# A change to a kernel

A Trainium2 kernel in Tile. Each change is traced through the code before it is run; then its result is given, and at the end why.

## The inputs

The reference program's inputs, by name, type and shape:

~~~text
x: float32 [16, 256, 256]
itok_B_0_6: int32 [16]
L0_cond_down_w: float32 [8, 256, 128]
L0_cond_down_b: float32 [8, 128]
L0_cond_up_w: float32 [8, 128, 256]
L0_cond_up_b: float32 [8, 256]
L0_cond_ln_g: float32 [8, 256]
L0_cond_ln_b: float32 [8, 256]
L0_ffn_gate_w: float32 [256, 8]
L0_ffn_gate_b: float32 [8]
L0_ffn_sh_w1: float32 [256, 1024]
L0_ffn_sh_b1: float32 [1024]
L0_ffn_sh_w2: float32 [1024, 256]
L0_ffn_sh_b2: float32 [256]
L0_ffn_ew1: float32 [8, 256, 1024]
L0_ffn_eb1: float32 [8, 1024]
L0_ffn_ew2: float32 [8, 1024, 256]
L0_ffn_eb2: float32 [8, 256]
~~~

## The kernel

This version passes the check below. Parts that the changes do not touch are left out, as marked.

~~~python
from contextlib import ExitStack
import concourse.bass as bass
import concourse.tile as tile
from concourse import mybir
from concourse.bass import ds
from concourse.masks import make_identity
from concourse._compat import with_exitstack
F32 = mybir.dt.float32
F16 = mybir.dt.float16
BF16 = mybir.dt.bfloat16
I32 = mybir.dt.int32
AF = mybir.ActivationFunctionType
ALU = mybir.AluOpType
AX = mybir.AxisListType
PSUM = bass.MemoryType.PSUM
DRAM = bass.MemoryType.DRAM
P = 128
NB = 16
S = 256
D = 256
FF = 1024
E = 8
NT = NB * S
NTILE = NT // P
NC = FF // P
KC = D // P
BLK = 256
NBLK = (2 * NT + E * (BLK - 1)) // BLK
NDYN = NBLK - E
NV = E * NT + NDYN * BLK
NBUF = 3
GRPS = (4, 4, 4, 4, 4, 4, 4, 4)
G0 = tuple(sum(GRPS[:g]) for g in range(len(GRPS) + 1))
TG = 1024
FILL = [(0, 0, 0, 0)] * 5 + [(1, 2, 2, 2)] * 12 + [(2, 2, 2, 2)] * 3
P0_AT = 9
N_ACT = 8
N_TAB = 4
MANUAL = ('SP',)
SCAT = 2
MID = (1, 3, 5)
O_W1 = 0
O_W2 = 2 * KC * FF
WCOLS = O_W2 + 2 * NC * D
TAILF = 11 + D
EXP_MASK = 0x7F800000
S_BITS = float((127 + 14 + 127) << 23)
R_BITS = float(14 << 23)
LN_EPS = 1e-5
RSQRT_SEED = float(0x5F3759DF)
# ... lines 51 to 66 left out
):
    nc = tc.nc
    keep = ctx.enter_context(tc.tile_pool(name="keep", bufs=1))
    hp = ctx.enter_context(tc.tile_pool(name="hp", bufs=2))
    dp = ctx.enter_context(tc.tile_pool(name="dp", bufs=1, space=DRAM))
    ps_a = ctx.enter_context(tc.tile_pool(name="ps_a", bufs=3, space=PSUM))
    ps_y = ctx.enter_context(tc.tile_pool(name="ps_y", bufs=2, space=PSUM))
    ps_t = ctx.enter_context(tc.tile_pool(name="ps_t", bufs=3, space=PSUM))
    scr = dp.tile([E, P, WCOLS], F16, tag="scr", name="scr")
    scrt = dp.tile([E, P, TAILF], F32, tag="scrt", name="scrt")
    xrow = dp.tile([NT, 2 * D], F16, tag="xrow", name="xrow")
    idx = dp.tile([NV, 1], I32, tag="idx", name="idx")
    yrow = dp.tile([2 * NT + NV, D], F32, tag="yrow", name="yrow")
    def const(shape, dt, name):
        return keep.tile(shape, dt, tag=name, name=name)
    base = const([P, NTILE, D], F32, "base")
    xlnT = const([P, NB, 2, KC, S], F16, "xlnT")
    wsh = const([P, WCOLS], F16, "wsh")
    tsh = const([P, 11], F32, "tsh")
    L = const([P, NTILE, E], F32, "L")
    oh = const([P, 2, NTILE, E], F32, "oh")
    m1 = const([P, NTILE], F32, "m1")
# ... lines 89 to 92 left out
    def pow2_scales(m, s_bits, r_bits):
        n = m.shape[1]
        e = hp.tile([P, n], I32, tag=f"p2e{n}", name=f"p2e{n}")
        nc.vector.tensor_scalar(m, m, 1e-18, None, ALU.max)
        nc.vector.tensor_scalar(e, m.bitcast(I32), EXP_MASK, None, ALU.bitwise_and)
        nc.vector.tensor_scalar(s_bits.bitcast(I32), e, -1.0, S_BITS, ALU.mult, ALU.add)
        nc.vector.tensor_scalar(r_bits.bitcast(I32), e, R_BITS, None, ALU.subtract)
    def allmax(dst, src):
        nc.gpsimd.partition_all_reduce(dst, src, P, bass.bass_isa.ReduceOp.max)
# ... lines 102 to 114 left out
    def x_scales():
        nc.vector.tensor_reduce(amx0[:, 0:1], gb_t[:, 0:16], AX.X, ALU.max, apply_absolute_value=True)
        nc.vector.tensor_reduce(amx0[:, 1:2], gb_t[:, 16:32], AX.X, ALU.max, apply_absolute_value=True)
        nc.vector.tensor_reduce(amx0[:, 2:3], gw32, AX.XY, ALU.max, apply_absolute_value=True)
        allmax(amx, amx0)
        nc.vector.tensor_tensor(hbound, amx[:, 0:1], amx[:, 1:2], ALU.add)
        nc.vector.tensor_scalar(hbound, hbound, 256.0, None, ALU.mult)
        nc.vector.tensor_scalar(mx[:, 0:1], amx[:, 0:1], 16.0, amx[:, 1:2], ALU.mult, ALU.add)
        nc.vector.tensor_copy(mx[:, 1:2], amx[:, 2:3])
        pow2_scales(mx, sx, rx)
        nc.vector.tensor_tensor(rlog, rx[:, 0:1], rx[:, 1:2], ALU.mult)
        nc.vector.tensor_scalar(gw[:, 0], gw32, sx[:, 1:2], None, ALU.mult)
        nc.vector.scalar_tensor_tensor(
            gw[:, 1], gw32, sx[:, 1:2], gw[:, 0], ALU.mult, ALU.subtract
        )
    pooled = []
    def anchor(ins):
        pooled[:] = [getattr(ins, "ins", ins)]
    def rsqrt(pool, r, var):
        V = nc.vector
        t = pool.tile([P, 2], F32, tag="rs_t", name="rs_t")
        a = pool.tile([P, 2], F32, tag="rs_a", name="rs_a")
        ri = r.bitcast(I32)
        V.tensor_scalar(a, var, LN_EPS, None, ALU.add)
        V.tensor_scalar(ri, a.bitcast(I32), 1, None, ALU.logical_shift_right)
        V.tensor_scalar(ri, ri, -1.0, RSQRT_SEED, ALU.mult, ALU.add)
        for _ in range(3):
            V.scalar_tensor_tensor(t, r, -0.5, r, ALU.mult, ALU.mult)
            V.tensor_tensor(t, t, a, ALU.mult)
            V.scalar_tensor_tensor(r, t, 1.5, r, ALU.add, ALU.mult)
    mhalf = const([P, 2], F32, "mhalf")
    nc.gpsimd.memset(mhalf, -0.5)
    half = const([P, 2], F32, "half")
    nc.gpsimd.memset(half, 0.5)
    warm = const([P, 2], F32, "warm")
    def mlp_steps(xin, w, tail, evac, act_hi=False):
        hh = hp.tile([P, 2, NC, BLK], F16, tag="hh", name="hh")
        w1 = w[:, O_W1 : O_W1 + 2 * KC * FF].rearrange("p (l k f) -> p l k f", l=2, k=KC)
        w2 = w[:, O_W2 : O_W2 + 2 * NC * D].rearrange("p (l c d) -> p l c d", l=2, c=NC)
        st = {}
        def g1(c):
            if c % 4 == 0:
                st["h"] = hp.tile([P, 4, BLK], F32, tag="h32", name="h32")
            h32 = st["h"]
            pa = ps_a.tile([P, BLK], F32, tag="pa", name="pa")
            seq = [(wl, xl, k) for k in range(KC) for wl, xl in ((0, 0), (0, 1), (1, 0))]
            for i, (wl, xl, k) in enumerate(seq):
                nc.tensor.matmul(
                    pa,
                    w1[:, wl, k, c * P : (c + 1) * P],
                    xin[:, xl, k, :],
                    start=i == 0,
                    stop=i == len(seq) - 1,
                )
            nc.scalar.activation(
                h32[:, c % 4, :],
                pa,
                AF.Gelu_apprx_tanh,
                bias=tail[:, c : c + 1],
                scale=tail[:, 8:9],
            )
            if c % 4 == 3:
                hi = hh[:, 0, c - 3 : c + 1, :]
                if act_hi:
                    nc.scalar.activation(hi, h32, AF.Copy, scale=tail[:, 9:10])
                else:
                    nc.vector.tensor_scalar(hi, h32, tail[:, 9:10], None, ALU.mult)
                later.append(
                    lambda: nc.vector.scalar_tensor_tensor(
                        hh[:, 1, c - 3 : c + 1, :], h32, tail[:, 9:10], hi,
                        ALU.mult, ALU.subtract,
                    )
                )
        def g2(c):
            if c == 0:
                st["py"] = ps_y.tile([P, 2, D], F32, tag="py", name="py")
            py = st["py"]
            t = c // 4
            seq = [
                (hl, wl, k)
                for k in range((c % 4) * 2, (c % 4) * 2 + 2)
                for hl, wl in ((0, 0), (0, 1), (1, 0))
            ]
            for i, (hl, wl, k) in enumerate(seq):
                mm = nc.tensor.matmul(
                    py[:, t, :],
                    hh[:, hl, k, t * P : (t + 1) * P],
                    w2[:, wl, k, :],
                    start=c % 4 == 0 and i == 0,
                    stop=c % 4 == 3 and i == len(seq) - 1,
                )
                last_mm[:] = [getattr(mm, "ins", mm)]
            if c == 7:
                later.append(lambda: evac(py))
        return g1, g2
# ... lines 210 to 212 left out
    def settle(n):
        for f in later[:n]:
            f()
        del later[:n]
    def unit_steps(unit):
# ... lines 218 to 220 left out
        for c in range(NC):
# ... lines 222 to 225 left out
            if prev is not None:
# ... lines 227 to 229 left out
                if c == NC - 1:
                    settle(9)
                yield
    def run_unit(unit):
        for _ in unit_steps(unit):
            pass
    def flush():
        g2 = pend.pop()
        settle(9)
        for c in range(NC):
            g2(c)
        settle(9)
    def shared_unit(b, act_hi=False):
        def evac(py):
            dst = base[:, 2 * b : 2 * b + 2, :]
            nc.vector.scalar_tensor_tensor(dst, py, tsh[:, 10:11], dst, ALU.mult, ALU.add)
        return mlp_steps(xlnT[:, b], wsh, tsh, evac, act_hi)
    wst = []
    def alloc_wst(pool):
        i = len(wst)
        wst.append(pool.tile([P, WCOLS], F16, tag=f"wst{i}", name=f"wst{i}", bufs=1))
    def prep_half(e, h):
        n = 2056 - 8 * h
        t = wp.tile([P, 2056], F32, tag="wf", name="wf", bufs=2)
        nc.sync.dma_start(t[:, 0:n], ew[e, :, h * 2056 : h * 2056 + n])
        return t
    def prep_load(e):
        return [prep_half(e, h) for h in range(2)]
    class Prep:
        def __init__(self, e, wf):
            self.e, self.wf = e, wf
            self.m0 = wp.tile([P, 3], F32, tag="m0", name="m0")
            self.m = wp.tile([P, 3], F32, tag="m", name="m")
            self.sc = wp.tile([P, 3], F32, tag="sc", name="sc")
            self.rc = wp.tile([P, 3], F32, tag="rc", name="rc")
            self.tl = wp.tile([P, 11], F32, tag="tl", name="tl")
        def square(self, h):
            o = 2 * h
            jk = wp.tile([P, 2048], BF16, tag="jk", name="jk", bufs=1)
            nc.scalar.activation(
                jk, self.wf[h][:, 0:2048], AF.Square, accum_out=self.m0[:, o : o + 1]
            )
        def bmax(self):
            nc.vector.tensor_reduce(
                self.m0[:, 1:2], self.wf[0][:, 2048:2056], AX.X, ALU.max,
                apply_absolute_value=True,
            )
        def root(self, h):
            m0, o = self.m0, 2 * h
            nc.gpsimd.tensor_tensor(m0[:, o : o + 1], m0[:, o : o + 1], half[:, 0:1], ALU.pow)
        def reduce(self, lo, hi):
            allmax(self.m[:, lo:hi], self.m0[:, lo:hi])
        def hscale(self):
            m = self.m
            nc.vector.tensor_scalar(m[:, 1:2], m[:, 0:1], hbound, m[:, 1:2], ALU.mult, ALU.add)
        def scales(self, lo, hi):
            pow2_scales(self.m[:, lo:hi], self.sc[:, lo:hi], self.rc[:, lo:hi])
        def tail1(self, tl):
            nc.vector.tensor_copy(tl[:, 0:8], self.wf[0][:, 2048:2056])
            nc.vector.tensor_tensor(tl[:, 8:9], rx[:, 0:1], self.rc[:, 0:1], ALU.mult)
            nc.vector.tensor_copy(tl[:, 9:10], self.sc[:, 1:2])
        def tail2(self, tl):
            rc = self.rc
            nc.vector.tensor_tensor(tl[:, 10:11], rc[:, 1:2], rc[:, 2:3], ALU.mult)
# ... lines 294 to 309 left out
        def weights(self):
            return wsh if self.e == E else wst[self.e % NBUF]
        def hi(self, h):
            w, o = self.weights(), (O_W1, O_W2)[h]
            nc.scalar.activation(
                w[:, o : o + 2048], self.wf[h][:, 0:2048], AF.Copy,
                scale=self.sc[:, 2 * h : 2 * h + 1],
            )
        def lo(self, h):
            w, o = self.weights(), (O_W1, O_W2)[h]
            nc.vector.scalar_tensor_tensor(
                w[:, o + 2048 : o + 4096], self.wf[h][:, 0:2048],
                self.sc[:, 2 * h : 2 * h + 1], w[:, o : o + 2048], ALU.mult, ALU.subtract,
            )
        def split_steps(self):
            e, tail = self.e, tst[self.e % NBUF]
            nc.vector.tensor_copy(tail[:, 0:11], self.tl)
            nc.sync.dma_start(tail[:, 11 : 11 + D], eb2[e : e + 1, :].partition_broadcast(P))
            for h in range(2):
                self.hi(h)
                yield
                self.lo(h)
                yield
        def steps(self):
            yield from self.scale_steps()
            yield from self.split_steps()
    def run(steps):
        for _ in steps:
            pass
    def store_split(e):
        for o in (O_W1, O_W2):
            nc.sync.dma_start(scr[e, :, o : o + 4096], wst[e % NBUF][:, o : o + 4096])
        nc.sync.dma_start(scrt[e], tst[e % NBUF])
    def adapter_load(ap, b, early=None):
        xt = ap.tile([P, 2, D], F32, tag="xt", name="xt", bufs=5)
        nc.sync.dma_start(xt, x[b * S : (b + 1) * S, :].rearrange("(t p) d -> p t d", p=P))
        xTt = ap.tile([P, KC, S], F32, tag="xTt", name="xTt", bufs=3)
        nc.sync.dma_start(xTt, xT[b])
        if early is not None:
            early()
        pid = nc.sync.value_load(ids_sb[0:1, b : b + 1], min_val=0, max_val=7)
        wa = ap.tile([P, 513], F32, tag="wa", name="wa", bufs=3)
        nc.sync.dma_start(wa, adp[ds(pid, 1)].rearrange("o p f -> (o p) f"))
        rw = ap.tile([P, 3, D], F32, tag="rw", name="rw", bufs=4)
        nc.sync.dma_start(
            rw.rearrange("p r d -> p (r d)"), rows[ds(pid, 1), :].partition_broadcast(P)
        )
        return xt, xTt, wa, rw
    def adapter_x(ap, loaded):
        y, xTt, wa, rw = loaded
        anchor(nc.gpsimd.tensor_tensor(y, y, rw[:, 0:1, :].broadcast_to([P, 2, D]), ALU.add))
        return y, xTt, wa, rw
    def adapter_z(ap, loaded):
        y, xTt, wa, rw = loaded
        pz = ps_t.tile([P, S], F32, tag="pt", name="pz")
        for k in range(KC):
            nc.tensor.matmul(
                pz, wa[:, k * P : (k + 1) * P], xTt[:, k, :], start=k == 0, stop=k == KC - 1
            )
        zT = ap.tile([P, S], F32, tag="zT", name="zT")
        nc.scalar.activation(zT, pz, AF.Relu, bias=wa[:, 512:513])
        return zT
    def adapter_up(loaded, zT):
        wa = loaded[2]
        py = ps_t.tile([P, 2, D], F32, tag="pt", name="pya")
        for t in range(2):
            nc.tensor.matmul(
                py[:, t, :], zT[:, t * P : (t + 1) * P], wa[:, 256:512], start=True, stop=True
            )
        return py
    def adapter_stats(ap, loaded, py):
        y, xTt, wa, rw = loaded
        nc.vector.tensor_tensor(y, py, y, ALU.add)
        st = ap.tile([P, 2, 6], F32, tag="st", name="st")
        mv = ap.tile([P, 2, 2], F32, tag="mv", name="mv")
        for t in range(2):
            nc.vector.bn_stats(st[:, t, :], y[:, t, :])
        for t in range(2):
            nc.vector.bn_aggr(mv[:, t, :], st[:, t, :])
        rstd = ap.tile([P, 2], F32, tag="rstd", name="rstd")
        rsqrt(ap, rstd, mv[:, :, 1])
        return rw, y, mv, rstd
    def adapter_ln(ap, b, st):
        rw, y, mv, rstd = st
        xn = base[:, 2 * b : 2 * b + 2, :]
        for t in range(2):
            nc.vector.scalar_tensor_tensor(
                y[:, t, :], y[:, t, :], mv[:, t, 0:1], rw[:, 1, :], ALU.subtract, ALU.mult
            )
        for t in range(2):
            nc.vector.scalar_tensor_tensor(
                xn[:, t, :], y[:, t, :], rstd[:, t : t + 1], rw[:, 2, :], ALU.mult, ALU.add
            )
        hl = ap.tile([P, 2, 2, D], F16, tag="hl", name="hl")
        nc.scalar.activation(hl[:, :, 0, :], xn, AF.Copy, scale=sx[:, 0:1])
        return xn, hl
    def adapter_lo(b, st):
        xn, hl = st
        nc.vector.scalar_tensor_tensor(
            hl[:, :, 1, :], xn, sx[:, 0:1], hl[:, :, 0, :], ALU.mult, ALU.subtract
        )
        nc.sync.dma_start(
            xrow[b * S : (b + 1) * S, :].rearrange("(t p) f -> p t f", p=P),
            hl.rearrange("p t l d -> p t (l d)"),
        )
    def adapter_T(b, st):
        hl = st[1]
        pt = ps_t.tile([P, 2, KC, S], F16, tag="pt", name="ptx")
        for t in range(2):
            for l in range(2):
                for k in range(KC):
                    nc.tensor.transpose(
                        pt[:, l, k, t * P : (t + 1) * P],
                        hl[:, t, l, k * P : (k + 1) * P],
                        ident,
                    )
        nc.scalar.activation(xlnT[:, b], pt, AF.Copy)
    def gate(b):
        pg = ps_t.tile([P, 2, E], F32, tag="pt", name="pg")
        for t in range(2):
            tok = slice(t * P, (t + 1) * P)
            seq = [(xl, wl, k) for k in range(KC) for xl, wl in ((0, 0), (0, 1), (1, 0))]
            for i, (xl, wl, k) in enumerate(seq):
                nc.tensor.matmul(
                    pg[:, t, :], xlnT[:, b, xl, k, tok], gw[:, wl, k, :],
                    start=i == 0, stop=i == len(seq) - 1,
                )
        nc.vector.scalar_tensor_tensor(
            L[:, 2 * b : 2 * b + 2, :], pg, rlog,
            gateb_b.unsqueeze(1).broadcast_to([P, 2, E]), ALU.mult, ALU.add,
        )
    def iota_f(n, name, base=0, step=1, cm=0, dt=F32):
        ti = const([P, n], I32, name + "_i")
        nc.gpsimd.iota(ti, pattern=[[step, n]], base=base, channel_multiplier=cm)
        if dt is I32:
            return ti
        tf = const([P, n], dt, name)
        nc.vector.tensor_copy(tf, ti)
        return tf
    rev8 = iota_f(E, "rev8", base=E, step=-1)
    vbase = iota_f(E, "vbase", step=NT)
    iota128 = iota_f(P, "iota128", dt=F16)
# ... lines 452 to 456 left out
    nc.vector.memset(ones, 1.0)
    mc = const([P, len(GRPS) + 1, E], F16, "mc")
    nc.vector.memset(mc[:, 0, :], 0.0)
    def route_top(rp, g):
        V = nc.vector
        j0, GRP = G0[g], GRPS[g]
        TJ = [P, GRP, E]
        js = slice(j0, j0 + GRP)
        rev_b = rev8.unsqueeze(1).broadcast_to(TJ)
        def rt(shape, dt, name):
            return rp.tile(shape, dt, tag=name, name=name)
        def first_max(src, m, o):
            i = rt([P, GRP], F32, "imax")
            t = rt(TJ, F32, "fm")
            V.tensor_reduce(m, src, AX.X, ALU.max)
            V.tensor_tensor(t, src, m.unsqueeze(2).broadcast_to(TJ), ALU.is_ge)
            V.tensor_tensor(t, t, rev_b, ALU.mult)
            V.tensor_reduce(i, t, AX.X, ALU.max)
            V.tensor_tensor(o, rev_b, i.unsqueeze(2).broadcast_to(TJ), ALU.is_equal)
        Lg = L[:, js, :]
        first_max(Lg, m1[:, js], oh[:, 0, js, :])
        L2 = rt(TJ, F32, "L2")
        V.scalar_tensor_tensor(L2, oh[:, 0, js, :], -3.0e38, Lg, ALU.mult, ALU.add)
        m2 = rt([P, GRP], F32, "m2")
        first_max(L2, m2, oh[:, 1, js, :])
        M = rt(TJ, F16, "M")
        V.tensor_tensor(M, oh[:, 0, js, :], oh[:, 1, js, :], ALU.add)
        ms = rt([P, E], F32, "ms")
        V.tensor_reduce(ms, M.rearrange("p j e -> p e j"), AX.X, ALU.add)
        V.tensor_tensor(mc[:, g + 1, :], mc[:, g, :], ms, ALU.add)
        return M
    def route_slots(rp, g, M):
        V = nc.vector
        j0, GRP = G0[g], GRPS[g]
        TJ = [P, GRP, E]
        js = slice(j0, j0 + GRP)
        def rt(shape, dt, name):
            return rp.tile(shape, dt, tag=name, name=name)
        pr = ps_t.tile(TJ, F32, tag="pt", name="pr")
        nc.tensor.matmul(pr, ltri, M, start=True, stop=False)
        for j in range(GRP - 1):
            n = GRP - 1 - j
            nc.tensor.matmul(
                pr[:, j + 1 :, :], ones, M[:, j : j + 1, :].broadcast_to([P, n, E]),
                start=False, stop=False,
            )
        nc.tensor.matmul(
            pr, ones, mc[:, g : g + 1, :].broadcast_to(TJ), start=False, stop=True
        )
        slot = rt(TJ, F32, "slot")
        V.tensor_tensor(slot, pr, vbase.unsqueeze(1).broadcast_to(TJ), ALU.add)
        t2 = rt([P, 2, GRP, E], F32, "t2")
        V.tensor_tensor(
            t2, oh[:, :, js, :], slot.unsqueeze(1).broadcast_to([P, 2, GRP, E]), ALU.mult
        )
        sl = rt([P, 2, GRP], F32, "sl")
        V.tensor_reduce(sl, t2, AX.X, ALU.add)
        V.tensor_copy(sli[:, :, js], sl)
        todo.extend((c, j) for j in range(j0, j0 + GRP) for c in range(2))
    todo = []
    def scatter_ids(n):
        for _ in range(min(n, len(todo))):
            c, j = todo.pop(0)
            with tc.issue_after(pooled[0]):
                ins = nc.gpsimd.indirect_dma_start(
                    out=idx[:, :],
                    out_offset=bass.IndirectOffsetOnAxis(ap=sli[:, c, j : j + 1], axis=0),
                    in_=tokid[:, c * NTILE + j : c * NTILE + j + 1],
                    in_offset=None,
                )
            apart("isc", ins)
    def apart(group, ins):
        ins = getattr(ins, "ins", ins)
        tc.declare_no_dep(ins, group=group, reason="rows of the scatters differ")
        tc.add_to_no_dep_group(group, ins)
# ... lines 532 to 534 left out
    NTH = NT // BLK
# ... lines 536 to 550 left out
    def block_table(rp):
        V = nc.vector
        def rt(shape, dt, name):
            return rp.tile(shape, dt, tag=name, name=name)
        pc = ps_t.tile([P, E], F32, tag="pt", name="pc")
# ... lines 556 to 602 left out
        pi = ps_t.tile([P, 2, P], F32, tag="pt", name="pi")
# ... lines 604 to 607 left out
        TD = [P, NDYN, E]
# ... lines 609 to 625 left out
    def top2_weights(rp):
        V = nc.vector
        T8 = [P, NTILE, E]
        def rt(shape, name):
            return rp.tile(shape, F32, tag=name, name=name, bufs=1)
# ... lines 631 to 638 left out
        for c in range(2):
            V.tensor_tensor(tmp, ex, oh[:, c], ALU.mult)
            V.tensor_reduce(pv[:, c, :], tmp, AX.X, ALU.add)
            V.tensor_tensor(pv[:, c, :], pv[:, c, :], rs, ALU.mult)
        den = rt([P, NTILE], "den")
        V.tensor_tensor(den, pv[:, 0, :], pv[:, 1, :], ALU.add)
        V.tensor_scalar(den, den, 1e-9, None, ALU.add)
        V.reciprocal(den, den)
        V.tensor_tensor(w1t, pv[:, 0, :], den, ALU.mult)
        V.tensor_tensor(w2t, pv[:, 1, :], den, ALU.mult)
    alloc_wst(keep)
    wp = ctx.enter_context(tc.tile_pool(name="wp", bufs=2))
    with tc.tile_pool(name="ap", bufs=2) as ap, tc.tile_pool(name="rp", bufs=1) as rp:
        fill = rp.tile([P, NV // P], I32, tag="fill", name="fill")
        nc.gpsimd.iota(fill, pattern=[[1, NV // P]], base=2 * NT, channel_multiplier=NV // P)
        def shared_steps():
            for b in range(NB):
                for _ in unit_steps(shared_unit(b, act_hi=b < N_ACT)):
                    yield False
                yield True
        fillers = shared_steps()
        def pump(n):
            scatter_ids(SCAT)
            for _ in range(n):
                next(fillers)
        def whole_unit():
            while not next(fillers, True):
                pass
        preps = iter(())
        def prep(n):
            for _ in range(n):
                next(preps, None)
        ld, zT, py, ys, hl, M = {}, {}, {}, {}, {}, {}
        ET = mybir.EngineType
        MAN = {getattr(ET, n) for n in MANUAL}
        with tc.manual_schedule(engines={ET.SP, ET.PE, ET.DVE, ET.Pool, ET.Activation}):
            nc.scalar.activation(warm, half, AF.Gelu_apprx_tanh)
            nc.sync.dma_start(ids_sb, ids)
            def first():
                nc.sync.dma_start(gb_t, lngb)
                nc.sync.dma_start(gw32, gate_w)
            ld[0] = adapter_load(ap, 0, first)
            wf = [prep_half(E, 0)]
            ld[1] = adapter_load(ap, 1)
            wf.append(prep_half(E, 1))
            nc.sync.dma_start(gateb_b, gate_b.partition_broadcast(P))
            nc.sync.dma_start(idx.rearrange("(p c) o -> p (c o)", p=P), fill)
            ld[2] = adapter_load(ap, 2)
            ld[3] = adapter_load(ap, 3)
            x_scales()
            ld[0] = adapter_x(ap, ld[0])
            zT[0] = adapter_z(ap, ld[0])
            py[0] = adapter_up(ld[0], zT.pop(0))
            pe = Prep(E, wf)
            pe.square(0)
            ys[0] = adapter_stats(ap, ld.pop(0), py.pop(0))
            pe.bmax()
            pe.root(0)
            pe.reduce(0, 2)
            zT[1] = adapter_z(ap, ld[1])
            hl[0] = adapter_ln(ap, 0, ys.pop(0))
            pe.hscale()
            pe.scales(0, 2)
            pe.hi(0)
            py[1] = adapter_up(ld[1], zT.pop(1))
            adapter_lo(0, hl[0])
            adapter_T(0, hl[0])
            ld[1] = adapter_x(ap, ld[1])
            pe.tail1(tsh)
            pe.lo(0)
            pe.square(1)
            ys[1] = adapter_stats(ap, ld.pop(1), py.pop(1))
            pe.root(1)
            pe.reduce(2, 3)
            pe.scales(2, 3)
            pe.tail2(tsh)
            pe.hi(1)
            pe.lo(1)
            ld[2] = adapter_x(ap, ld[2])
        with tc.manual_schedule(engines=MAN):
            for i in range(2, NB + 4):
                f = FILL[i]
                if 3 < i + 2 < NB:
                    ld[i + 2] = adapter_load(ap, i + 2)
                if i + 1 < NB:
                    ld[i + 1] = adapter_x(ap, ld[i + 1])
                if i == P0_AT - 2:
                    prep(99)
                    wf = prep_load(0)
                if i == P0_AT:
                    preps = Prep(0, wf).steps()
                if 0 < i - 2 < NB:
                    adapter_T(i - 2, hl[i - 2])
                pump(f[0])
                if i < NB:
                    zT[i] = adapter_z(ap, ld[i])
                if 0 <= i - 1 < NB:
                    hl[i - 1] = adapter_ln(ap, i - 1, ys.pop(i - 1))
                pump(f[1])
                prep(1)
                if 0 <= i - 2 < NB:
                    gate(i - 2)
                if i < NB:
                    py[i] = adapter_up(ld[i], zT.pop(i))
                if 0 <= i - 1 < NB:
                    adapter_lo(i - 1, hl[i - 1])
                pump(f[2])
                prep(1)
                if i < NB:
                    ys[i] = adapter_stats(ap, ld.pop(i), py.pop(i))
                b = i - 2
                if b >= 0 and 2 * b + 2 in G0:
                    g = G0.index(2 * b + 2) - 1
                    M[g] = route_top(rp, g)
                pump(f[3])
                prep(1)
                b = i - 3
                if b >= 0 and 2 * b + 2 in G0:
                    g = G0.index(2 * b + 2) - 1
                    route_slots(rp, g, M.pop(g))
            scatter_ids(99)
            prep(99)
            nc.sync.dma_start(sb2_b, sb2.partition_broadcast(P))
            block_table(rp)
        with tc.issue_after(counted[0]):
            for _ in range(N_TAB):
                whole_unit()
    cp = ctx.enter_context(tc.tile_pool(name="cp", bufs=3))
    alloc_wst(cp)
    alloc_wst(cp)
    last_gather = []
    def block_gather(s):
        xg = cp.tile([P, 2, 2 * D], F16, tag="xg", name="xg", bufs=4)
        for t in range(2):
            ins = nc.gpsimd.indirect_dma_start(
                out=xg[:, t, :],
                out_offset=None,
                in_=xrow[:, :],
                in_offset=bass.IndirectOffsetOnAxis(ap=gtab[:, t, s : s + 1], axis=0),
            )
        last_gather[:] = [getattr(ins, "ins", ins)]
        return xg
    def block_weights(s):
        q = s - E
        e = nc.sync.value_load(meta[0:1, 0, q : q + 1], min_val=0, max_val=E - 1)
        chg = nc.sync.value_load(meta[0:1, 1, q : q + 1], min_val=0, max_val=1)
        kw = dict(cond=chg, cond_hint=False)
        src = scr[ds(e, 1)].rearrange("o p f -> (o p) f")
        w = wst[s % NBUF]
        nc.sync.dma_start(tst[s % NBUF], scrt[ds(e, 1)].rearrange("o p f -> (o p) f"), **kw)
        for lo in (O_W1, O_W2):
            nc.sync.dma_start(w[:, lo : lo + 4096], src[:, lo : lo + 4096], **kw)
    def block_T(xg):
        pt = ps_t.tile([P, 2, KC, BLK], F16, tag="pt", name="ptg")
        for t in range(2):
            for l in range(2):
                for k in range(KC):
                    o = l * D + k * P
                    nc.tensor.transpose(
                        pt[:, l, k, t * P : (t + 1) * P], xg[:, t, o : o + P], ident
                    )
        xgT = cp.tile([P, 2, KC, BLK], F16, tag="xgT", name="xgT", bufs=2)
        nc.vector.tensor_copy(xgT, pt)
        return xgT
    def block_unit(s, xgT):
        tail = tst[s % NBUF]
        def evac(py):
            ysb = cp.tile([P, 2, D], F32, tag="ysb", name="ysb", bufs=2)
# ... lines 807 to 820 left out
    def combine_load(g):
        yl = wst[g % NBUF].bitcast(F32).rearrange("p (c j d) -> p c j d", c=2, d=D)
        for c in range(2):
            r0 = c * NT + g * TG
            nc.sync.dma_start(
                yl[:, c], yrow[r0 : r0 + TG, :].rearrange("(j p) d -> p j d", p=P)
            )
        return yl
    def combine(b, yl):
        for t in range(2):
            j = 2 * b + t
            for c, w in ((0, w1t), (1, w2t)):
                nc.vector.scalar_tensor_tensor(
                    base[:, j, :], yl[:, c, j % (TG // P), :], w[:, j : j + 1], base[:, j, :],
                    ALU.mult, ALU.add,
                )
        nc.sync.dma_start(
            out[b * S : (b + 1) * S, :].rearrange("(t p) d -> p t d", p=P),
            base[:, 2 * b : 2 * b + 2, :],
        )
    def add_x(b):
        xr = cp.tile([P, 2, D], F32, tag="xr", name="xr", bufs=2)
        nc.sync.dma_start(xr, x[b * S : (b + 1) * S, :].rearrange("(t p) d -> p t d", p=P))
        bb = base[:, 2 * b : 2 * b + 2, :]
        nc.gpsimd.tensor_tensor(bb, bb, xr, ALU.add)
        nc.gpsimd.tensor_tensor(bb, bb, sb2_b.unsqueeze(1).broadcast_to([P, 2, D]), ALU.add)
    with tc.manual_schedule(engines={ET.SP}):
# ... lines 848 to 924 left out
def kernel(**inputs):
# ... lines 926 to 932 left out
    for name, a in _layout(inputs).items():
        a = _np.ascontiguousarray(a)
        arrays[f"in_{name}_dram"] = a
        args.append(
            nc.dram_tensor(
# ... lines 938 to 940 left out
    args.append(nc.dram_tensor("out_0_dram", (NT, D), F32, kind="ExternalOutput").ap())
# ... lines 942 to 946 left out
~~~

## The check

Each version is built for the chip and then run in the instruction-level simulator with its race detector on. The run must end, and the outputs must be finite and agree with the reference within bounds. A version can fail by a data race, a semaphore race, a deadlock, NaN or inf, wrong values, a read of memory that it has not written, or a refusal by the build. The simulator fills memory that was never written with NaN and refuses most reads of bytes that still belong to an earlier tile. Tile gives a tile its slot at its first write; tiles of one tag take their slots in the order in which the code first writes them, while other ready work may be reordered; a deadlock over slots is found when the kernel is built.

## Change 1, to the kernel above

~~~diff
--- before.py
+++ after.py
@@ -32,8 +32,8 @@
 GRPS = (4, 4, 4, 4, 4, 4, 4, 4)
 G0 = tuple(sum(GRPS[:g]) for g in range(len(GRPS) + 1))
 TG = 1024
-FILL = [(0, 0, 0, 0)] * 5 + [(1, 2, 2, 2)] * 12 + [(2, 2, 2, 2)] * 3
-P0_AT = 9
+P0_AT = 5
+RATIO = 1.0
 N_ACT = 8
 N_TAB = 4
 MANUAL = ('SP',)
@@ -130,20 +130,23 @@
     pooled = []
     def anchor(ins):
         pooled[:] = [getattr(ins, "ins", ins)]
-    def rsqrt(pool, r, var):
+    def rsqrt(pool, r, var, n):
         V = nc.vector
-        t = pool.tile([P, 2], F32, tag="rs_t", name="rs_t")
-        a = pool.tile([P, 2], F32, tag="rs_a", name="rs_a")
-        ri = r.bitcast(I32)
+        t = pool.tile([P, n], F32, tag=f"rs_t{n}", name="rs_t")
+        a = pool.tile([P, n], F32, tag=f"rs_a{n}", name="rs_a")
         V.tensor_scalar(a, var, LN_EPS, None, ALU.add)
-        V.tensor_scalar(ri, a.bitcast(I32), 1, None, ALU.logical_shift_right)
-        V.tensor_scalar(ri, ri, -1.0, RSQRT_SEED, ALU.mult, ALU.add)
+        yield
+        V.tensor_scalar(
+            r.bitcast(I32), a.bitcast(I32), -0.5, RSQRT_SEED, ALU.mult, ALU.add
+        )
+        yield
         for _ in range(3):
             V.scalar_tensor_tensor(t, r, -0.5, r, ALU.mult, ALU.mult)
+            yield
             V.tensor_tensor(t, t, a, ALU.mult)
+            yield
             V.scalar_tensor_tensor(r, t, 1.5, r, ALU.add, ALU.mult)
-    mhalf = const([P, 2], F32, "mhalf")
-    nc.gpsimd.memset(mhalf, -0.5)
+            yield
     half = const([P, 2], F32, "half")
     nc.gpsimd.memset(half, 0.5)
     warm = const([P, 2], F32, "warm")
@@ -245,6 +248,7 @@
             nc.vector.scalar_tensor_tensor(dst, py, tsh[:, 10:11], dst, ALU.mult, ALU.add)
         return mlp_steps(xlnT[:, b], wsh, tsh, evac, act_hi)
     wst = []
+    junk = [xlnT[:, NB - 2 : NB].rearrange("p b l k s -> p (b l k s)")]
     def alloc_wst(pool):
         i = len(wst)
         wst.append(pool.tile([P, WCOLS], F16, tag=f"wst{i}", name=f"wst{i}", bufs=1))
@@ -265,9 +269,8 @@
             self.tl = wp.tile([P, 11], F32, tag="tl", name="tl")
         def square(self, h):
             o = 2 * h
-            jk = wp.tile([P, 2048], BF16, tag="jk", name="jk", bufs=1)
             nc.scalar.activation(
-                jk, self.wf[h][:, 0:2048], AF.Square, accum_out=self.m0[:, o : o + 1]
+                junk[0], self.wf[h][:, 0:2048], AF.Square, accum_out=self.m0[:, o : o + 1]
             )
         def bmax(self):
             nc.vector.tensor_reduce(
@@ -341,16 +344,16 @@
             nc.sync.dma_start(scr[e, :, o : o + 4096], wst[e % NBUF][:, o : o + 4096])
         nc.sync.dma_start(scrt[e], tst[e % NBUF])
     def adapter_load(ap, b, early=None):
-        xt = ap.tile([P, 2, D], F32, tag="xt", name="xt", bufs=5)
+        xt = ap.tile([P, 2, D], F32, tag="xt", name="xt", bufs=6)
         nc.sync.dma_start(xt, x[b * S : (b + 1) * S, :].rearrange("(t p) d -> p t d", p=P))
-        xTt = ap.tile([P, KC, S], F32, tag="xTt", name="xTt", bufs=3)
+        xTt = ap.tile([P, KC, S], F32, tag="xTt", name="xTt", bufs=4)
         nc.sync.dma_start(xTt, xT[b])
         if early is not None:
             early()
         pid = nc.sync.value_load(ids_sb[0:1, b : b + 1], min_val=0, max_val=7)
-        wa = ap.tile([P, 513], F32, tag="wa", name="wa", bufs=3)
+        wa = ap.tile([P, 513], F32, tag="wa", name="wa", bufs=4)
         nc.sync.dma_start(wa, adp[ds(pid, 1)].rearrange("o p f -> (o p) f"))
-        rw = ap.tile([P, 3, D], F32, tag="rw", name="rw", bufs=4)
+        rw = ap.tile([P, 3, D], F32, tag="rw", name="rw", bufs=6)
         nc.sync.dma_start(
             rw.rearrange("p r d -> p (r d)"), rows[ds(pid, 1), :].partition_broadcast(P)
         )
@@ -367,8 +370,7 @@
                 pz, wa[:, k * P : (k + 1) * P], xTt[:, k, :], start=k == 0, stop=k == KC - 1
             )
         zT = ap.tile([P, S], F32, tag="zT", name="zT")
-        nc.scalar.activation(zT, pz, AF.Relu, bias=wa[:, 512:513])
-        return zT
+        return zT, lambda: nc.scalar.activation(zT, pz, AF.Relu, bias=wa[:, 512:513])
     def adapter_up(loaded, zT):
         wa = loaded[2]
         py = ps_t.tile([P, 2, D], F32, tag="pt", name="pya")
@@ -377,34 +379,45 @@
                 py[:, t, :], zT[:, t * P : (t + 1) * P], wa[:, 256:512], start=True, stop=True
             )
         return py
-    def adapter_stats(ap, loaded, py):
-        y, xTt, wa, rw = loaded
-        nc.vector.tensor_tensor(y, py, y, ALU.add)
-        st = ap.tile([P, 2, 6], F32, tag="st", name="st")
-        mv = ap.tile([P, 2, 2], F32, tag="mv", name="mv")
-        for t in range(2):
-            nc.vector.bn_stats(st[:, t, :], y[:, t, :])
-        for t in range(2):
-            nc.vector.bn_aggr(mv[:, t, :], st[:, t, :])
-        rstd = ap.tile([P, 2], F32, tag="rstd", name="rstd")
-        rsqrt(ap, rstd, mv[:, :, 1])
-        return rw, y, mv, rstd
-    def adapter_ln(ap, b, st):
+    def adapter_stats(ap, loads, pys):
+        n = len(loads)
+        st = ap.tile([P, 2 * n, 6], F32, tag=f"st{n}", name="st")
+        mv = ap.tile([P, 2 * n, 2], F32, tag=f"mv{n}", name="mv")
+        rstd = ap.tile([P, 2 * n], F32, tag=f"rstd{n}", name="rstd")
+        for i in range(n):
+            y = loads[i][0]
+            nc.vector.tensor_tensor(y, pys[i], y, ALU.add)
+            yield 600
+            for t in range(2):
+                nc.vector.bn_stats(st[:, 2 * i + t, :], y[:, t, :])
+                yield 335
+        for j in range(2 * n):
+            nc.vector.bn_aggr(mv[:, j, :], st[:, j, :])
+            yield
+        yield from rsqrt(ap, rstd, mv[:, :, 1], 2 * n)
+        for i in range(n):
+            y, xTt, wa, rw = loads[i]
+            yield (rw, y, mv[:, 2 * i : 2 * i + 2, :], rstd[:, 2 * i : 2 * i + 2])
+    def adapter_ln(b, st):
         rw, y, mv, rstd = st
         xn = base[:, 2 * b : 2 * b + 2, :]
         for t in range(2):
             nc.vector.scalar_tensor_tensor(
                 y[:, t, :], y[:, t, :], mv[:, t, 0:1], rw[:, 1, :], ALU.subtract, ALU.mult
             )
+            yield 396
         for t in range(2):
             nc.vector.scalar_tensor_tensor(
                 xn[:, t, :], y[:, t, :], rstd[:, t : t + 1], rw[:, 2, :], ALU.mult, ALU.add
             )
+            yield 396
+    def adapter_hi(ap, b):
         hl = ap.tile([P, 2, 2, D], F16, tag="hl", name="hl")
+        xn = base[:, 2 * b : 2 * b + 2, :]
         nc.scalar.activation(hl[:, :, 0, :], xn, AF.Copy, scale=sx[:, 0:1])
-        return xn, hl
-    def adapter_lo(b, st):
-        xn, hl = st
+        return hl
+    def adapter_lo(b, hl):
+        xn = base[:, 2 * b : 2 * b + 2, :]
         nc.vector.scalar_tensor_tensor(
             hl[:, :, 1, :], xn, sx[:, 0:1], hl[:, :, 0, :], ALU.mult, ALU.subtract
         )
@@ -412,8 +425,7 @@
             xrow[b * S : (b + 1) * S, :].rearrange("(t p) f -> p t f", p=P),
             hl.rearrange("p t l d -> p t (l d)"),
         )
-    def adapter_T(b, st):
-        hl = st[1]
+    def adapter_T(b, hl):
         pt = ps_t.tile([P, 2, KC, S], F16, tag="pt", name="ptx")
         for t in range(2):
             for l in range(2):
@@ -423,7 +435,7 @@
                         hl[:, t, l, k * P : (k + 1) * P],
                         ident,
                     )
-        nc.scalar.activation(xlnT[:, b], pt, AF.Copy)
+        return lambda: nc.scalar.activation(xlnT[:, b], pt, AF.Copy)
     def gate(b):
         pg = ps_t.tile([P, 2, E], F32, tag="pt", name="pg")
         for t in range(2):
@@ -434,7 +446,7 @@
                     pg[:, t, :], xlnT[:, b, xl, k, tok], gw[:, wl, k, :],
                     start=i == 0, stop=i == len(seq) - 1,
                 )
-        nc.vector.scalar_tensor_tensor(
+        return lambda: nc.vector.scalar_tensor_tensor(
             L[:, 2 * b : 2 * b + 2, :], pg, rlog,
             gateb_b.unsqueeze(1).broadcast_to([P, 2, E]), ALU.mult, ALU.add,
         )
@@ -469,22 +481,31 @@
             i = rt([P, GRP], F32, "imax")
             t = rt(TJ, F32, "fm")
             V.tensor_reduce(m, src, AX.X, ALU.max)
+            yield
             V.tensor_tensor(t, src, m.unsqueeze(2).broadcast_to(TJ), ALU.is_ge)
+            yield
             V.tensor_tensor(t, t, rev_b, ALU.mult)
+            yield
             V.tensor_reduce(i, t, AX.X, ALU.max)
+            yield
             V.tensor_tensor(o, rev_b, i.unsqueeze(2).broadcast_to(TJ), ALU.is_equal)
+            yield
         Lg = L[:, js, :]
-        first_max(Lg, m1[:, js], oh[:, 0, js, :])
+        yield from first_max(Lg, m1[:, js], oh[:, 0, js, :])
         L2 = rt(TJ, F32, "L2")
         V.scalar_tensor_tensor(L2, oh[:, 0, js, :], -3.0e38, Lg, ALU.mult, ALU.add)
+        yield
         m2 = rt([P, GRP], F32, "m2")
-        first_max(L2, m2, oh[:, 1, js, :])
+        yield from first_max(L2, m2, oh[:, 1, js, :])
         M = rt(TJ, F16, "M")
         V.tensor_tensor(M, oh[:, 0, js, :], oh[:, 1, js, :], ALU.add)
+        yield
         ms = rt([P, E], F32, "ms")
         V.tensor_reduce(ms, M.rearrange("p j e -> p e j"), AX.X, ALU.add)
+        yield
         V.tensor_tensor(mc[:, g + 1, :], mc[:, g, :], ms, ALU.add)
-        return M
+        yield
+        yield M
     def route_slots(rp, g, M):
         V = nc.vector
         j0, GRP = G0[g], GRPS[g]
@@ -505,13 +526,17 @@
         )
         slot = rt(TJ, F32, "slot")
         V.tensor_tensor(slot, pr, vbase.unsqueeze(1).broadcast_to(TJ), ALU.add)
+        yield
         t2 = rt([P, 2, GRP, E], F32, "t2")
         V.tensor_tensor(
             t2, oh[:, :, js, :], slot.unsqueeze(1).broadcast_to([P, 2, GRP, E]), ALU.mult
         )
+        yield
         sl = rt([P, 2, GRP], F32, "sl")
         V.tensor_reduce(sl, t2, AX.X, ALU.add)
+        yield
         V.tensor_copy(sli[:, :, js], sl)
+        yield
         todo.extend((c, j) for j in range(j0, j0 + GRP) for c in range(2))
     todo = []
     def scatter_ids(n):
@@ -649,7 +674,7 @@
     alloc_wst(keep)
     wp = ctx.enter_context(tc.tile_pool(name="wp", bufs=2))
     with tc.tile_pool(name="ap", bufs=2) as ap, tc.tile_pool(name="rp", bufs=1) as rp:
-        fill = rp.tile([P, NV // P], I32, tag="fill", name="fill")
+        fill = xlnT[:, NB - 3].rearrange("p l k s -> p (l k s)").bitcast(I32)[:, 0 : NV // P]
         nc.gpsimd.iota(fill, pattern=[[1, NV // P]], base=2 * NT, channel_multiplier=NV // P)
         def shared_steps():
             for b in range(NB):
@@ -657,21 +682,59 @@
                     yield False
                 yield True
         fillers = shared_steps()
-        def pump(n):
+        clock = {"pe": 0.0, "dve": 0.0}
+        delayed = []
+        def at(k, f):
+            delayed.append([k, f])
+            return delayed[-1]
+        def force(d):
+            if d in delayed:
+                delayed.remove(d)
+                d[1]()
+        def substep():
+            next(fillers)
+            clock["pe"] += 650
+            clock["dve"] += 190
             scatter_ids(SCAT)
-            for _ in range(n):
-                next(fillers)
+            for d in list(delayed):
+                d[0] -= 1
+                if d[0] <= 0:
+                    delayed.remove(d)
+                    d[1]()
+        def dve(ns):
+            clock["dve"] += ns
+            while clock["pe"] < clock["dve"] * RATIO:
+                substep()
+        def pe(ns, k=0):
+            clock["pe"] += ns
+            for _ in range(k):
+                substep()
+        def merge(*gens):
+            res = [[] for _ in gens]
+            live = list(range(len(gens)))
+            while live:
+                for g in list(live):
+                    v = next(gens[g], "end")
+                    if v == "end":
+                        live.remove(g)
+                    elif v is None or isinstance(v, int):
+                        dve(v or 75)
+                    else:
+                        res[g].append(v)
+            return res
+        def chain(*gens):
+            for g in gens:
+                yield from g
+        def call(f, ns=75):
+            f()
+            yield ns
         def whole_unit():
             while not next(fillers, True):
                 pass
-        preps = iter(())
-        def prep(n):
-            for _ in range(n):
-                next(preps, None)
-        ld, zT, py, ys, hl, M = {}, {}, {}, {}, {}, {}
         ET = mybir.EngineType
-        MAN = {getattr(ET, n) for n in MANUAL}
-        with tc.manual_schedule(engines={ET.SP, ET.PE, ET.DVE, ET.Pool, ET.Activation}):
+        ALLE = {ET.SP, ET.PE, ET.DVE, ET.Activation}
+        ld, hl, ys = {}, {}, {}
+        with tc.manual_schedule(engines=ALLE | {ET.Pool}):
             nc.scalar.activation(warm, half, AF.Gelu_apprx_tanh)
             nc.sync.dma_start(ids_sb, ids)
             def first():
@@ -686,83 +749,139 @@
             ld[2] = adapter_load(ap, 2)
             ld[3] = adapter_load(ap, 3)
             x_scales()
-            ld[0] = adapter_x(ap, ld[0])
-            zT[0] = adapter_z(ap, ld[0])
-            py[0] = adapter_up(ld[0], zT.pop(0))
-            pe = Prep(E, wf)
-            pe.square(0)
-            ys[0] = adapter_stats(ap, ld.pop(0), py.pop(0))
-            pe.bmax()
-            pe.root(0)
-            pe.reduce(0, 2)
-            zT[1] = adapter_z(ap, ld[1])
-            hl[0] = adapter_ln(ap, 0, ys.pop(0))
-            pe.hscale()
-            pe.scales(0, 2)
-            pe.hi(0)
-            py[1] = adapter_up(ld[1], zT.pop(1))
+            def up(b):
+                z, f = adapter_z(ap, ld[b])
+                f()
+                return adapter_up(ld[b], z)
+            def now(gen):
+                return [v for v in gen if not (v is None or isinstance(v, int))]
+            adapter_x(ap, ld[0])
+            py = up(0)
+            ps = Prep(E, wf)
+            ps.square(0)
+            (ys[0],) = now(adapter_stats(ap, [ld[0]], [py]))
+            ps.bmax()
+            ps.root(0)
+            ps.reduce(0, 2)
+            now(adapter_ln(0, ys.pop(0)))
+            hl[0] = adapter_hi(ap, 0)
+            py = up(1)
+            ps.hscale()
+            ps.scales(0, 2)
+            ps.hi(0)
             adapter_lo(0, hl[0])
-            adapter_T(0, hl[0])
-            ld[1] = adapter_x(ap, ld[1])
-            pe.tail1(tsh)
-            pe.lo(0)
-            pe.square(1)
-            ys[1] = adapter_stats(ap, ld.pop(1), py.pop(1))
-            pe.root(1)
-            pe.reduce(2, 3)
-            pe.scales(2, 3)
-            pe.tail2(tsh)
-            pe.hi(1)
-            pe.lo(1)
-            ld[2] = adapter_x(ap, ld[2])
-        with tc.manual_schedule(engines=MAN):
-            for i in range(2, NB + 4):
-                f = FILL[i]
-                if 3 < i + 2 < NB:
-                    ld[i + 2] = adapter_load(ap, i + 2)
-                if i + 1 < NB:
-                    ld[i + 1] = adapter_x(ap, ld[i + 1])
-                if i == P0_AT - 2:
-                    prep(99)
-                    wf = prep_load(0)
-                if i == P0_AT:
-                    preps = Prep(0, wf).steps()
-                if 0 < i - 2 < NB:
-                    adapter_T(i - 2, hl[i - 2])
-                pump(f[0])
-                if i < NB:
-                    zT[i] = adapter_z(ap, ld[i])
-                if 0 <= i - 1 < NB:
-                    hl[i - 1] = adapter_ln(ap, i - 1, ys.pop(i - 1))
-                pump(f[1])
-                prep(1)
-                if 0 <= i - 2 < NB:
-                    gate(i - 2)
-                if i < NB:
-                    py[i] = adapter_up(ld[i], zT.pop(i))
-                if 0 <= i - 1 < NB:
-                    adapter_lo(i - 1, hl[i - 1])
-                pump(f[2])
-                prep(1)
-                if i < NB:
-                    ys[i] = adapter_stats(ap, ld.pop(i), py.pop(i))
-                b = i - 2
-                if b >= 0 and 2 * b + 2 in G0:
-                    g = G0.index(2 * b + 2) - 1
-                    M[g] = route_top(rp, g)
-                pump(f[3])
-                prep(1)
-                b = i - 3
-                if b >= 0 and 2 * b + 2 in G0:
-                    g = G0.index(2 * b + 2) - 1
-                    route_slots(rp, g, M.pop(g))
+            adapter_T(0, hl[0])()
+            adapter_x(ap, ld[1])
+            ps.tail1(tsh)
+            ps.lo(0)
+            ps.square(1)
+            (ys[1],) = now(adapter_stats(ap, [ld[1]], [py]))
+            ps.root(1)
+            ps.reduce(2, 3)
+            now(adapter_ln(1, ys.pop(1)))
+            hl[1] = adapter_hi(ap, 1)
+            ps.scales(2, 3)
+            ps.tail2(tsh)
+            ps.hi(1)
+            adapter_lo(1, hl[1])
+            ps.lo(1)
+            adapter_x(ap, ld[2])
+            adapter_x(ap, ld[3])
+        with tc.manual_schedule(engines=ALLE):
+            NP = NB // 2
+            lev = []
+            preps = None
+            for p in range(1, NP + 3):
+                top, slots, stats, ln = [], [], [], []
+                if p + 1 < NP:
+                    for b in (2 * p + 2, 2 * p + 3):
+                        ld[b] = adapter_load(ap, b)
+                if p == P0_AT:
+                    preps = Prep(0, prep_load(0)).steps()
+                if p < NP:
+                    zs = []
+                    for b in (2 * p, 2 * p + 1):
+                        z, f = adapter_z(ap, ld[b])
+                        pe(1708, 1)
+                        zs.append((z, at(1, f)))
+                if p == 1:
+                    at(1, adapter_T(1, hl[1]))
+                    pe(856, 1)
+                for f in lev:
+                    f()
+                lev = []
+                g = G0.index(4 * (p - 1)) - 1 if 4 * (p - 1) in G0[1:] and p - 2 < NP else None
+                segs = []
+                if 1 < p and p - 1 < NP:
+                    segs.append(chain(adapter_ln(2 * p - 2, ys[2 * p - 2]), adapter_ln(2 * p - 1, ys[2 * p - 1])))
+                if g is not None:
+                    segs.append(route_top(rp, g))
+                if preps is not None:
+                    segs.append(call(lambda: next(preps, None)))
+                if p < NP:
+                    pys = []
+                    def ups():
+                        for _ in range(6):
+                            yield 0
+                        for i, b in enumerate((2 * p, 2 * p + 1)):
+                            force(zs[i][1])
+                            pys.append(adapter_up(ld[b], zs[i][0]))
+                            pe(1708)
+                            yield 0
+                    segs.append(ups())
+                res = merge(*segs)
+                M = [v for r in res for v in r]
+                if 1 < p and p - 1 < NP:
+                    for b in (2 * p - 2, 2 * p - 1):
+                        hl[b] = adapter_hi(ap, b)
+                segs = []
+                if p < NP:
+                    segs.append(adapter_stats(ap, [ld[2 * p], ld[2 * p + 1]], pys))
+                if g is not None:
+                    segs.append(route_slots(rp, g, M[0]))
+                if 1 < p and p - 1 < NP:
+                    def los():
+                        for _ in range(3):
+                            yield 0
+                        for b in (2 * p - 2, 2 * p - 1):
+                            adapter_lo(b, hl[b])
+                            yield 663
+                    segs.append(los())
+                if preps is not None:
+                    segs.append(call(lambda: next(preps, None)))
+                res = merge(*segs)
+                if p < NP:
+                    ys[2 * p], ys[2 * p + 1] = res[0]
+                if p + 1 < NP:
+                    for b in (2 * p + 2, 2 * p + 3):
+                        adapter_x(ap, ld[b])
+                if preps is not None:
+                    next(preps, None)
+                if p - 1 < NP:
+                    ds_ = []
+                    if p > 1:
+                        for b in (2 * p - 2, 2 * p - 1):
+                            ds_.append(at(1, adapter_T(b, hl[b])))
+                            pe(856, 1)
+                    pe(0, 1)
+                    for d in ds_:
+                        force(d)
+                    for b in (2 * p - 2, 2 * p - 1):
+                        lev.append(gate(b))
+                        pe(300)
+                if preps is not None:
+                    next(preps, None)
+            while delayed:
+                substep()
+            if preps is not None:
+                run(preps)
             scatter_ids(99)
-            prep(99)
             nc.sync.dma_start(sb2_b, sb2.partition_broadcast(P))
             block_table(rp)
         with tc.issue_after(counted[0]):
             for _ in range(N_TAB):
                 whole_unit()
+    junk[0] = xlnT[:, 0:2].rearrange("p b l k s -> p (b l k s)")
     cp = ctx.enter_context(tc.tile_pool(name="cp", bufs=3))
     alloc_wst(cp)
     alloc_wst(cp)
~~~

### Trace

1. The diff, in order.
   - `FILL` goes; `P0_AT` becomes 5 and `RATIO` is 1.0.
   - `rsqrt` becomes a generator with a fused seed; `mhalf` goes.
   - The `jk` tile is replaced by `junk[0]`, a view of `xlnT` blocks 14 and 15.
   - Bufs: xt 5→6, xTt 3→4, wa 3→4, rw 4→6.
   - `adapter_z`, `adapter_T` and `gate` return their PSUM evacuation as a lambda.
   - Stats run in pairs; ln splits into ln and hi; routing functions become generators.
   - `fill` becomes a view of `xlnT` block 13.
   - A clock, a delay list and `merge` replace `pump`; the main loop goes by pairs, p = 1..10, with SP, PE, DVE and Activation in manual order.
   - `junk[0]` later moves to `xlnT` blocks 0 and 1.

2. Seed. Previously: shift right by 1, then times -1 plus the seed. Now `-0.5` times the int bits plus `RSQRT_SEED`, on an fp32 ALU. Integers above 2^24 round by tens of units, tiny against the magic seed's own error, and three Newton rounds follow. `t` and `a` are [P, n] with n = 4 against `mv[:, :, 1]` of 4 columns; the shapes agree. `now` must be used for n = 1: `adapter_stats(ap, [ld[0]], [py])` makes one tuple, so `(ys[0],) =` unpacks. No printed line reads `mhalf`.

3. `junk` size: 2·2·2·256 = 2048 fp16 elements, matching `self.wf[h][:, 0:2048]`. Does a square overwrite live `xlnT`? T(14) and T(15) come at p = 8. Prep 0 starts at p = 5 and takes four steps a trip, so 15 steps go before T(14). `scale_steps` is partly left out; where its squares fall is not printed, though an early place is natural, as every later scale needs them. The write after the square is tracked as WAW on the same tile. At the later move, units 0 and 1 must be finished: step 6 counts it.

4. `fill`: NBLK = 10232//256 = 39, NDYN = 31, NV = 40704, NV/P = 318 int32. Block 13 holds 1024 fp16 = 512 int32. The iota writes all 318 columns before the DMA to `idx` reads them; T(13) overwrites at p = 7 under a tracked dependency. Blocks 13 and 14–15 are disjoint.

5. Load slots. At p the live xt and rw are blocks 2p-2 .. 2p+3, six of each, since ln(2p-2) comes after the loads. Six bufs suffice: for p = 2, blocks 6 and 7 take slots of 0 and 1, whose ln ran in the prelude. xTt and wa: 2p .. 2p+3, four. For p = 6, blocks 14 and 15; p = 7 loads none. hl: two per trip, last read by T at the trip's end, next written in the following trip. mv4 and rstd4: one from p-1 read in the first merge, before p's is written in the second, two bufs.

6. Does the pacing outrun the data or exhaust `fillers`? Let D = dve - pe; a substep lowers D by 460.
   - p = 1: three substeps and 4272 of PE give -5652; `ups` adds 600 and takes 3416; stats add 3665: -4803; `pe(0,1)` and gates: -5863, n = 4.
   - p = 2: two z, -10199, n = 6; merge one -10381; merge two +5516: -4865; T, T, one more and gates: -8557, n = 9.
   - Each trip drifts -2694, so `while clock["pe"] < clock["dve"]` never fires. p = 7 ends at n = 34, p = 8 at 37.

   Unit b needs `xlnT[:, b]`. With 37 steps, and 8 to 17 a unit, at most unit 4 is reached, whose T ran at p = 3. No early read, no `StopIteration`. The 37 steps already pass units 0 and 1, before the four `whole_unit()` calls, which also closes the later `junk`.

7. The old pumps made 108 steps; 71 fewer now. Are the remaining shared units still drained? `unit_steps` and the tail at 848 to 924 are left out, so the yields per unit and the later use of `fillers` cannot be told. The costs 650 and 190 match six fp16 matmuls and a sixteenth of a unit's DVE work, which suggests 16 yields a unit; then 108 plus four units did not finish 16 units before either, and the tail must drain some. This stays a risk of wrong values, not a printed fault.

8. Slots of tag "pt", three of them. At the end of p, `gate` takes two (pg a, pg b) that only `lev` releases. In p+1, pz a takes the third and pz b needs a fourth before `for f in lev` is reached in the text. Does this lock? PE waits at pz b; the readers of pg a sit on DVE, a separate queue. What stands before them on DVE is the substep after pz b (S2). A lock needs an S2 DVE operation that reads S2's own matmuls: the `evac` in the step of `g2(7)` with `settle(9)`. Activation's read of pz a may be stuck behind S2's gelu, but pg a is enough.

9. S2 falls on n = 6, 11, 16, 21, 26, 31 for p = 2..7. With 8 steps plus a True for unit 0 and 16 plus a True after, `g2(7)` falls on 25 and 42. With yields only under `prev is not None`, it falls on 9, 18, 27, 36. Neither meets an S2. A third layout, 8 yields for every unit, would give 17 and 26 and meet p = 6; the printed indentation of `yield` speaks against it. A `hi` on DVE occurs only from unit 8. n = 16 may be `g1(3)`; its lo is deferred by `later`, though the settle line is left out.

10. Other pt uses. pya a: `force(zs[0][1])` precedes it. pya b: `force(zs[1][1])` precedes it, with pya a live. `pr`: pya a and b live, third slot free, read before its first yield. T tiles: each read in its own substep, forced before the gates. At p = 1 pz2, pz3 and ptx1 fit in three. These close.

11. Routing. `4 * (p - 1) in G0[1:]` gives g = 0 at p = 2 and 7 at p = 9; the gates of those blocks are in `lev` run just before. `M[0]` is the only non-int yielded in the first merge. `todo` is filled after the last yield, and `merge` runs each generator to its end. 64 scatters; `scatter_ids(99)` takes the rest. `adapter_lo` follows `adapter_hi`, and reads base before the shared evac of that block.

12. Space. Growth: 2048 + 2048 + about 2080 + 6144 = 12320 B; savings: 4096 + 1280 + 32. Net about 7 KiB. Tiles counted: keep near 110800, hp 24576, wp 16800, ap 54000, near 206200 B against about 208 KiB. The rp tiles of `block_table` are partly left out, so the total cannot be formed; the removal of `jk`, `fill` and `mhalf` buys back part of the growth.

13. Weighing. No certain fault stands in the printed lines. Risks, earliest first: a build refusal for space, a slot deadlock if the substep phase differs from step 9, and shared units not drained. The riskiest new access is pz b in the fourth "pt" place, closed by `for f in lev: f()` on the DVE queue with no evac in that substep. A pass is expected, with moderate confidence.

Verdict before the run: it passes the check (chance of passing: 62 in 100).

### Result

The version passed the check.

## Why change 1 passed

A near version read memory that it had not written, or went out of bounds:

~~~text
RuntimeError: Attempt to read data for sbuf tensor zT_590 (id: 128) accessed memory that's potentially conflicting with
  - zT_441 (line 372, id: 112)
~~~

From that version to this one:

~~~diff
--- before.py
+++ after.py
@@ -687,4 +687,9 @@
         def at(k, f):
             delayed.append([k, f])
+            return delayed[-1]
+        def force(d):
+            if d in delayed:
+                delayed.remove(d)
+                d[1]()
         def substep():
             next(fillers)
@@ -799,6 +804,5 @@
                         z, f = adapter_z(ap, ld[b])
                         pe(1708, 1)
-                        at(1, f)
-                        zs.append(z)
+                        zs.append((z, at(1, f)))
                 if p == 1:
                     at(1, adapter_T(1, hl[1]))
@@ -821,5 +825,6 @@
                             yield 0
                         for i, b in enumerate((2 * p, 2 * p + 1)):
-                            pys.append(adapter_up(ld[b], zs[i]))
+                            force(zs[i][1])
+                            pys.append(adapter_up(ld[b], zs[i][0]))
                             pe(1708)
                             yield 0
@@ -854,9 +859,12 @@
                     next(preps, None)
                 if p - 1 < NP:
+                    ds_ = []
                     if p > 1:
                         for b in (2 * p - 2, 2 * p - 1):
-                            at(1, adapter_T(b, hl[b]))
+                            ds_.append(at(1, adapter_T(b, hl[b])))
                             pe(856, 1)
                     pe(0, 1)
+                    for d in ds_:
+                        force(d)
                     for b in (2 * p - 2, 2 * p - 1):
                         lev.append(gate(b))
~~~

The place most likely to break is the second `zT` of each pair. `adapter_z` now returns the Relu as a lambda, and in the loop over p only a `substep` or `force` issues it. For the first block, the substep in the next `pe(1708, 1)` does so. At p = 1 the second is issued by the `pe(856, 1)` after `adapter_T(1, hl[1])`. From p = 2 nothing issues it before `adapter_up`: `merge` calls `substep` only while `clock["pe"] < clock["dve"] * RATIO`. Recounted, dve minus pe is -10199 when that merge starts at p = 2, and the merge can add at most 4818, so the loop stays idle.

The near version still called `adapter_up(ld[b], zs[i])`. Its matmul thus stood before the Relu that writes the tile, and the read met bytes of an earlier tile of that tag: `zT_590` against `zT_441`. The message names the tiles; p = 2 as the first trip is likely, not shown.

Here `force(zs[i][1])` issues the Relu before `adapter_up`. The rule, from the check: a tile gets its slot at its first write, and most reads of bytes that still belong to an earlier tile are refused, so the write must come before the read; here the Relu must stand before the matmul in the code. Before the change, `adapter_z` issued the Relu itself.

On a chip. No chip run of this version is shown, and a pass in the simulator leaves that open.

The trace in hindsight. The forecast was right. Step 10 holds the deciding line, "`force(zs[1][1])` precedes it", but uses it for "pt" slots; no step asks whether `zT` is written, though step 6 shows the loop idle.

False: step 6, "merge one -10381". It counts one `adapter_ln`; both give 3168, so -8797, then -3281, and -6973 at the end of p = 2, not "-8557". "Each trip drifts -2694" is -1110, or -960 with preps. The idle loop and the step counts survive. Step 5's "mv4 and rstd4" are tagged `mv2` and `rstd2`, because `adapter_stats` names them by its two loads; only the `rsqrt` tiles carry a 4. Its count of two bufs holds.

Step 6's "No early read" skips block 1: in step 9's layout of yields only under `prev`, step 2 would start unit 1 before `adapter_T(1, ...)`, so the pass likely excludes it.

Steps 7, 9 and 12 rested on left-out lines; the result settles the drain, slots and space.

To carry over. When a change returns a tile's only write as a deferred call, find for each reader what issues that call first, and run the pacing counters by hand to see whether a conditional step ever fires.
